# A change to a kernel

A Trainium2 kernel in raw Bass. Each change is traced through the code before it is run; then its result is given, and at the end why.

## The inputs

The reference program's inputs, by name, type and shape:

~~~text
L0_attn_x: float32 [2, 2048, 256]
L0_attn_qkv_w: float32 [768, 256]
L0_attn_qkv_b: float32 [768]
L0_attn_out_w: float32 [256, 256]
L0_attn_out_b: float32 [256]
L0_ffn_router_w0: float32 [256, 32]
L0_ffn_wg0: float32 [32, 256, 128]
L0_ffn_wu0: float32 [32, 256, 128]
L0_ffn_wd0: float32 [32, 128, 256]
L0_ffn_router_w1: float32 [256, 32]
L0_ffn_wg1: float32 [32, 256, 128]
L0_ffn_wu1: float32 [32, 256, 128]
L0_ffn_wd1: float32 [32, 128, 256]
L1_attn_Wq: float32 [256, 256]
L1_attn_Wk: float32 [256, 256]
L1_attn_Wv: float32 [256, 256]
L1_attn_Wb: float32 [256, 16]
L1_attn_Wg: float32 [256, 16]
L1_attn_Wo: float32 [256, 256]
L1_attn_bo: float32 [256]
L1_attn_ln1_g: float32 [256]
L1_attn_ln1_b: float32 [256]
L1_attn_ln2_g: float32 [256]
L1_attn_ln2_b: float32 [256]
L1_attn_w1: float32 [256, 1024]
L1_attn_b1: float32 [1024]
L1_attn_w2: float32 [1024, 256]
L1_attn_b2: float32 [256]
L1_ffn_norm_g: float32 [256]
L1_ffn_norm_b: float32 [256]
L1_ffn_slot_g: float32 [256]
L1_ffn_slot_b: float32 [256]
L1_ffn_scale: float32 [1]
L1_ffn_slot_embeds: float32 [16, 64, 256]
L1_ffn_Wg: float32 [16, 256, 512]
L1_ffn_bg: float32 [16, 512]
L1_ffn_Wu: float32 [16, 256, 512]
L1_ffn_bu: float32 [16, 512]
L1_ffn_Wd: float32 [16, 512, 256]
L1_ffn_bd: float32 [16, 256]
~~~

## The kernel

This version passes the check below. Parts that the changes do not touch are left out, as marked.

~~~python
from contextlib import ExitStack
import numpy as np
import concourse.bass as bass
from concourse import mybir
F32 = mybir.dt.float32
BF16 = mybir.dt.bfloat16
I32 = mybir.dt.int32
U32 = mybir.dt.uint32
ALU = mybir.AluOpType
ACT = mybir.ActivationFunctionType
X = mybir.AxisListType.X
P = 128
D = 256
KD = D // P
B = 2
S = 2048
T = B * S
NT = T // P
ST = S // P
H = 16
HD = D // H
EPS = 1e-5
class Steps:
    def __init__(self, sem, per=1, ahead=2):
        self.sem, self.per, self.ahead = sem, per, ahead
    def prime(self, eng):
        eng.sem_inc(self.sem, self.per * self.ahead)
    def at(self, t, j=None):
        return t * self.per + (self.ahead * self.per + (self.per if j is None else j))
    def before(self, t, back=None):
        back = self.ahead if back is None else back
        return t * self.per + (self.ahead - back + 1) * self.per
class Transfers:
    def __init__(self, sems, per=1, soft=False):
        self.sems, self.per, self.primed, self.ring = sems, per, 0 if soft else 32, len(sems)
    def prime(self, eng):
        for s in self.sems:
            eng.sem_inc(s, 32 * self.per)
    def at(self, t, p):
        step = 32 // self.ring
        return t * (step * self.per) + (self.primed + 32 - step * p) * self.per
# ... lines 42 to 45 left out
    def before(self, t, p):
        step = 32 // self.ring
        return t * (step * self.per) + (32 - step * p) * self.per
def hold(eng, gate):
    eng.sem_inc(gate, 1)
# ... lines 51 to 65 left out
class Semaphores:
# ... lines 67 to 72 left out
    def take(self, name, soft=False):
        if soft:
            return self.lasting.enter_context(self.nc.semaphore(name))
# ... lines 76 to 80 left out
            def _(sp):
                for sem in self.taken:
                    sp.sem_clear(sem)
        self.ctx.close()
        self.taken = []
class Phase:
    def __init__(self, nc, name, sems):
        self.nc, self.name, self.sems, self.ctx = nc, name, sems, ExitStack()
# ... lines 89 to 93 left out
    def sb(self, name, shape, dt=F32):
        return self.ctx.enter_context(self.nc.sbuf_tensor(f"{self.name}_{name}", shape, dt))
    def ps(self, name, shape, dt=F32):
        return self.ctx.enter_context(self.nc.psum_tensor(f"{self.name}_{name}", shape, dt))
    def sem(self, name, soft=False):
        return self.sems.take(f"{self.name}_{name}", soft)
    def steps(self, name, per=1, ahead=2):
        return Steps(self.sem(name), per, ahead)
    def transfers(self, name, per=1, soft=False, ring=2):
        return Transfers([self.sem(f"{name}{p}", soft) for p in range(ring)], per, soft)
# ... lines 104 to 111 left out
        def _(pool):
            pool.memset(ident[:, :], 0.0).then_inc(zeroed, 1)
            pool.wait_ge(zeroed, 1)
            pool.affine_select(out=ident[:, :], in_=ident[:, :], compare_op=ALU.not_equal, fill=1.0,
                               base=0, pattern=[[-1, P]], channel_multiplier=1).then_inc(made, 1)
            pool.wait_ge(made, 1)
GT = 4
GP = GT * P
# ... lines 120 to 141 left out
    both = np.stack([lay(cos), lay(sin)], axis=1)
# ... lines 143 to 166 left out
        gate = ph.sem("gate")
# ... lines 168 to 181 left out
        block = ph.block()
        @block.sync
        def _(sp):
            x_landed.prime(sp)
            sp.dma_start(w_in[:, :, :], qkv_w.rearrange("(c p) d -> p c d", p=P)).then_inc(w_in_landed, 16)
            sp.dma_start(bias[:, :], row_broadcast(qkv_b)).then_inc(consts_in, 16)
            sp.dma_start(rope_sb[:, :, :, :], rope).then_inc(consts_in, 16)
            def load(t, p):
                sp.wait_ge(norm.sem, norm.before(t))
                hold(sp, gate)
                sp.dma_start(x_in[:, p, :, :], x[bass.ds(t * GP, GP), :].rearrange("(n q) c -> q n c", q=P)).then_inc(x_landed.sems[p], 32)
            staged(sp, N, load)
# ... lines 194 to 289 left out
def phase_attention(nc, sems, qk_sb, v_sb, o_sb, ident, ident_bf, zeros, slots_x, slots_y, zeroed):
    PARTS = 3
    PAIRS = 6 * HD
# ... lines 293 to 306 stand in the diff
    UI = ITEMS // CH
    QI = UI // GS
    LEAD = 6
    with Phase(nc, "att", sems) as ph:
        k_stack = ph.sb("k_stack", [P, 2, ST, ROWS], BF16)
        q_stack = ph.sb("q_stack", [P, 2, ST, PAIRS], BF16)
# ... lines 313 to 319 stand in the diff
        sums = ph.sb("sums", [P, NT, H])
        maxes = ph.sb("maxes", [P, 2, ST, CH])
# ... lines 322 to 329 stand in the diff
        set_up = ph.sem("set_up")
# ... lines 331 to 333 left out
        gate = ph.sem("gate")
        turned = ph.steps("turned", KINDS)
        kept = ph.steps("kept", KINDS)
        max_scores = ph.steps("max_scores", ITEMS)
        reduced = ph.steps("reduced", ITEMS)
        max_found = ph.steps("max_found", CH)
# ... lines 340 to 347 stand in the diff
        o_summed = ph.steps("o_summed", CH)
        o_out = ph.steps("o_out", 2 * CH)
        divided = ph.sem("divided")
        block = ph.block()
        def heads(step):
# ... lines 353 to 357 left out
            def rounds(eng):
# ... lines 359 to 362 left out
                    head(h * 2 + 1, h, 1, 2)
# ... lines 364 to 369 stand in the diff
            return (n, p, c + 1) if c + 1 < CH else (n + 1, 1 - p, 0)
        def item(n, p, j, q):
            i = QI * (j + LEAD) + q
            return (n, p, i) if i < ITEMS else (n + 1, 1 - p, i - ITEMS)
        @block.sync
        def _(sp):
            zero_slots(nc, sp, zeros, slots_x, slots_y, zeroed)
            sp.wait_ge(zeroed, 16 * ZEROINGS)
# ... lines 378 to 470 left out
        def _(pe):
# ... lines 472 to 498 left out
            def first_pass(n, p, i):
                tile, c = divmod(i, CH)
                if i == 0:
# ... lines 502 to 530 stand in the diff
                c, g = divmod(j, GS)
                def seek(q):
# ... lines 533 to 542 stand in the diff
                    turn_output(*previous(n, c))
# ... lines 544 to 551 left out
                if g == 3 and (c + 1 < CH or left >= 1):
# ... lines 553 to 565 stand in the diff
                turn_keys(0, 0, g)
# ... lines 567 to 576 left out
        def _(act):
# ... lines 578 to 590 left out
            def keep_output(n, chunk):
                act.wait_ge(pv.sem, pv.at(n, (chunk + 1) * GS))
                act.wait_ge(o_turned.sem, o_turned.at(n, chunk))
                nc.scalar.copy(o_t[:, :], ps_o[:, :]).then_inc(o_kept.sem, 1)
# ... lines 595 to 605 stand in the diff
# ... lines 606 to 622 left out
        def _(v):
# ... lines 624 to 627 left out
            v.memset(k_stack[:, 1, :, PAIRS:ROWS], 1.0).then_inc(set_up, 1)
            v.memset(v_h[:, :, :, HD:VW], 0.0).then_inc(set_up, 1)
            v.wait_ge(set_up, 3)
            v.memset(v_h[:, :, :, HD:HD + 1], 1.0).then_inc(set_up, 1)
# ... lines 632 to 638 stand in the diff
                v.wait_ge(reduced.sem, reduced.at(n, (c + 1) * UI))
                v.wait_ge(max_split.sem, max_split.at(n, 4 * (c - 1)))
                v.tensor_reduce(neg_max[:, c % 2, :], maxes[:, p, c * WT:(c + 1) * WT, :], X, ALU.max,
                                negate=True).then_inc(max_found.sem, 1)
# ... lines 643 to 691 left out
        ps_x = [ph.ps(f"ps_x{k}", [P, GP]) for k in range(KD)]
        ps_y = ph.ps("ps_y", [P, GT, D])
        ps_l = [ph.ps(f"ps_l{i}", [P, GT, 2 * GE]) for i in range(2)]
        gate = ph.sem("gate")
# ... lines 696 to 713 left out
        block = ph.block()
# ... lines 715 to 842 left out
        both = ph.sb("both", [P, NT, GE], BF16)
        before = ph.sb("before", [P, NT + 1, GE], BF16)
# ... lines 845 to 865 left out
        block = ph.block()
# ... lines 867 to 957 left out
        def _(act):
            act.wait_ge(step, n["shifted"])
            nc.scalar.activation(work[:, :, :, :], work[:, :, :, :], ACT.Exp).then_inc(exped, 1)
            nc.scalar.activation(gap[:, :, :, :], gap[:, :, :, :], ACT.Exp).then_inc(exped, 1)
# ... lines 962 to 992 left out
    rows = slots_x.shape[0]
# ... lines 994 to 1019 left out
        gate = ph.sem("gate")
# ... lines 1021 to 1031 left out
        stored = ph.transfers("stored")
        block = ph.block()
# ... lines 1034 to 1058 left out
        def _(pool):
            if g == 0:
                for to in range(G):
                    scatter_tokens(pool, to, xn_sb, pos, slots_x, scattered[to])
                pool.wait_ge(scattered[G - 1], 16 * SCATTERS)
# ... lines 1064 to 1113 left out
        def _(v):
            for s in (h_ready, h_t_ready):
                s.prime(v)
            def multiply(t, p):
                v.wait_ge(silu.sem, silu.at(t))
                v.tensor_tensor(h[:, p % 2, :], gs[:, p % 2, :], ps_g[p % 2][:, HID:2 * HID], ALU.mult).then_inc(h_ready.sem, 1)
            def keep_h(t, p):
                v.wait_ge(h_turned.sem, h_turned.at(t))
                v.tensor_copy(h_t[:, p % 2, :], ps_h[p % 2][:, 0:P]).then_inc(h_t_ready.sem, 1)
            staged(v, N, multiply, keep_h, unroll=2 * GT)
PW = 3 * D + 2 * H
# ... lines 1125 to 1154 left out
        gate = ph.sem("gate")
# ... lines 1156 to 1176 left out
        stored = ph.transfers("stored")
        block = ph.block()
# ... lines 1179 to 1338 left out
CL = 16
NC = T // CL
NCB = S // CL
# ... lines 1342 to 1348 stand in the diff
        qk_in = ph.sb("qk_in", [P, 2, 2 * D])
        k_t = ph.sb("k_t", [P, 2, KD, P])
# ... lines 1351 to 1356 stand in the diff
        set_up = ph.sem("set_up")
        landed = ph.transfers("landed")
        turned = ph.steps("turned")
        kept = ph.steps("kept", 3)
        grams = ph.steps("grams", 2)
# ... lines 1362 to 1367 stand in the diff
        @block.sync
# ... lines 1369 to 1374 stand in the diff
                sp.dma_start(qk_in[:, p, :], proj[bass.ds(t * P, P), 0:2 * D]).then_inc(landed.sems[p], 32)
            def store(t, p):
                sp.wait_ge(selected.sem, selected.at(t))
# ... lines 1378 to 1385 stand in the diff
                s.prime(pe)
            def turn(t, p):
                pe.wait_ge(landed.sems[p], landed.at(t, p))
# ... lines 1389 to 1423 left out
        def _(v):
# ... lines 1425 to 1431 left out
            def select(t, p):
                v.wait_ge(stored.sems[p], stored.before(t, p))
                for pair in range(2):
                    got = ps_g[pair][:, :, 0:256].rearrange("q r (x i) -> q r x i", i=32)
# ... lines 1436 to 1438 left out
                    for i in range(2):
                        v.scalar_tensor_tensor(out[:, p, pair, i], got[:, i, :, CL:2 * CL], halves[:, 1:2], tmp[:, pair, i],
                                               ALU.mult, ALU.add).then_inc(selected.sem, 1)
# ... lines 1442 to 1472 stand in the diff
            return x[r // 2 * S:(r // 2 + 1) * S]
        @block.sync
# ... lines 1475 to 1498 stand in the diff
                    load(r + 1)
# ... lines 1500 to 1564 stand in the diff
                v.memset(t_t[:, :, t, :, t], 1.0).then_inc(t_clear, 1)
# ... lines 1566 to 1581 stand in the diff
    with Phase(nc, "mix", sems) as ph:
        pr = ph.sb("pr", [P, LOADS, PW])
        tp_in = ph.sb("tp_in", [P, LOADS, 2 * H, CL])
        fac_in = ph.sb("fac_in", [P, LOADS, 2, H])
        ends = ph.sb("ends", [P, B, H])
        ends_wide = ph.sb("ends_wide", [P, B, H, HD])
        b_gam = ph.sb("b_gam", [P, 2, H])
# ... lines 1589 to 1596 stand in the diff
        ps_e = ph.ps("ps_e", [P, GP])
        gate = ph.sem("gate")
# ... lines 1599 to 1602 left out
        landed = ph.transfers("landed", 3, ring=LOADS)
        wide_t = ph.steps("wide_t", 2, LOADS)
        wide_p = ph.steps("wide_p", 2, LOADS)
        kv_scaled = ph.steps("kv_scaled", 3, LOADS)
# ... lines 1607 to 1617 stand in the diff
# ... lines 1618 to 1621 left out
        def _(sp):
# ... lines 1623 to 1626 left out
            def load(t, p):
# ... lines 1628 to 1635 left out
                sp.dma_start(pr[:, p, :], proj[bass.ds(t * P, P), :]).then_inc(landed.sems[p], 32)
                sp.dma_start(tp_in[:, p].rearrange("q x t -> q (x t)"),
                             t_p[bass.ds(t * P, P)].rearrange("n a r x -> n (a r x)")).then_inc(landed.sems[p], 32)
# ... lines 1639 to 1654 stand in the diff
            qk_scaled.prime(pool)
            pool.wait_ge(ends_in, 16)
            pool.tensor_copy(ends_wide[:, :, :, :], ends[:, :, :].unsqueeze(3).to_broadcast([P, B, H, HD])).then_inc(ends_wid, 1)
            def wide_of(x):
                return x.unsqueeze(2).to_broadcast([P, H, HD])
            def third(p, i):
                return pr[:, p, i * D:(i + 1) * D].rearrange("q (h d) -> q h d", h=H)
            def scale_kv(t, p):
                beta = pr[:, p, 3 * D:3 * D + H]
# ... lines 1664 to 1670 left out
                pool.tensor_tensor(k_v[:, p % 2, :, 0, :], third(p, 1), wide_of(b_gam[:, p % 2, :]), ALU.mult).then_inc(kv_scaled.sem, 1)
            def scale_qk(t, p):
# ... lines 1673 to 1681 stand in the diff
            for s in (firsts, seconds, turned):
                s.prime(pe)
            pe.wait_ge(ends_wid, 1)
            for i in range(B):
                for half in range(KD):
                    c = (i * KD + half) * P
                    mm = pe.transpose(ps_e[:, c:c + P], ends_wide[:, i, half * HALF:(half + 1) * HALF, :].rearrange("q h d -> q (h d)"), ident[:, :])
            mm.then_inc(ends_turned, 1)
            def first(t, p):
# ... lines 1691 to 1696 stand in the diff
                        own = slice(32 * r, 32 * r + 32)
                        mm = pe.matmul(ps_x[p % 2][own, 32 * h:32 * h + 32], wide[own, p % 2, place(h), :, :].rearrange("q a t -> q (a t)"),
                                       k_v[own, p % 2, h, :, :].rearrange("q a d -> q (a d)"), start=True, stop=True, skip_group_check=True)
                mm.then_inc(firsts.sem, 1)
            def second(t, p):
# ... lines 1702 to 1705 left out
                for h in range(H):
                    for r in range(4):
                        own = slice(32 * r, 32 * r + 32)
                        mm = pe.matmul(ps_y[p % 2][own, 32 * h:32 * h + 32], wide[own, p % 2, H + place(h), :, :].rearrange("q a t -> q (a t)"),
# ... lines 1710 to 1719 stand in the diff
            staged(pe, NT, first, second, turn)
        @block.scalar
        def _(act):
# ... lines 1723 to 1727 left out
            def widen_t(t, p):
                act.wait_ge(landed.sems[p], landed.at(t, p))
                act.wait_ge(firsts.sem, firsts.before(t))
                widen(p, slice(0, H), wide_t)
            def keep_x(t, p):
# ... lines 1733 to 1739 stand in the diff
# ... lines 1740 to 1750 left out
# ... lines 1751 to 1765 stand in the diff
    SETS = B * KD
    with Phase(nc, "chain", sems) as ph:
# ... lines 1768 to 1777 left out
        gate = ph.sem("gate")
        cleared = ph.sem("cleared")
# ... lines 1780 to 1787 left out
        stored = ph.transfers("stored", SETS)
        block = ph.block()
# ... lines 1790 to 1792 left out
        def _(sp):
# ... lines 1794 to 1796 left out
            def load(t, p):
# ... lines 1798 to 1800 left out
                for s in range(SETS):
                    b, half = divmod(s, KD)
                    sp.dma_start(k_in[32 * s:32 * s + CL, p, :, :],
                                 k_end.rearrange("(n t) x -> n t x", t=CL)[bass.ds(t * CB + b * NCB, CB)][:, :, half * P:(half + 1) * P].rearrange("n t x -> t n x")).then_inc(k_landed.sems[p], 32)
            def store(t, p):
# ... lines 1806 to 1808 left out
                for s in range(SETS):
                    b, half = divmod(s, KD)
# ... lines 1811 to 1917 left out
        rows = ph.sb("rows", [P, 4, D])
# ... lines 1919 to 1938 left out
        gate = ph.sem("gate")
# ... lines 1940 to 1964 left out
        block = ph.block()
# ... lines 1966 to 2136 left out
        rows = ph.sb("rows", [P, 2, D])
# ... lines 2138 to 2144 left out
        ps = [ph.ps(f"ps{i}", [P, KD, GP]) for i in range(2)]
        ps_b = ph.ps("ps_b", [P, P])
        gate = ph.sem("gate")
# ... lines 2148 to 2157 left out
        block = ph.block()
        HALVES = JT // GT
        @block.sync
        def _(sp):
            sp.dma_start(se[:, :, :, :].rearrange("q a n c -> q (a n) c"),
                         slot_embeds.rearrange("e s d -> (e s) d").rearrange("(n p) c -> p n c", p=P)).then_inc(consts_in, 16)
            sp.dma_start(rows[:, 0, :], row_broadcast(slot_g)).then_inc(consts_in, 16)
            sp.dma_start(rows[:, 1, :], row_broadcast(slot_b)).then_inc(consts_in, 16)
            sp.dma_start(scale_col[:, :], row_broadcast(scale)).then_inc(consts_in, 16)
            for i, vec in enumerate((bg, bu)):
                sp.dma_start(bias_rows[i * SE * FT:(i + 1) * SE * FT, :], vec.rearrange("e (f p) -> (e f) p", p=P)).then_inc(consts_in, 16)
        @block.scalar
        def _(act):
            fetched.prime(act)
            def fetch(t, p):
                act.wait_ge(turned.sem, turned.before(t))
                hold(act, gate)
                nc.scalar.copy(flat(xs[:, p]), flat(xf_sb[:, bass.ds(t * GT, GT), :])).then_inc(fetched.sem, 1)
            staged(act, N, fetch)
# ... lines 2177 to 2244 left out
        ps = [ph.ps(f"ps{i}", [P, GP]) for i in range(TB)]
        ps_r = [ph.ps(f"ps_r{i}", [P, GP]) for i in range(2)]
        gate = ph.sem("gate")
# ... lines 2248 to 2251 left out
        sums = ph.steps("sums")
# ... lines 2253 to 2256 left out
        stored = ph.transfers("stored", TB)
        block = ph.block()
# ... lines 2259 to 2264 left out
        def _(sp):
            stored.prime(sp)
            def store(t, p, b):
                for i in range(TB):
                    sp.wait_ge(kept.sem, kept.at(t, i + 1))
                    hold(sp, gate)
                    sp.dma_start(logits_t[b * TB + i, bass.ds(t - b * JT, 1), :, :].rearrange("a q c -> q (a c)"),
                                 logit[:, p, i, :]).then_inc(stored.sems[p], 32)
            per_sequence(sp, store)
# ... lines 2274 to 2357 left out
        ps_s = ph.ps("ps_s", [P, KD, NS])
        gate = ph.sem("gate")
# ... lines 2360 to 2365 left out
        sums = ph.steps("sums")
# ... lines 2367 to 2369 left out
        block = ph.block()
# ... lines 2371 to 2451 left out
RING = 4
def load_soft_expert(sp, t, p, buffers, weights, landed):
    for dst, src in zip(buffers, weights):
# ... lines 2455 to 2467 left out
        gate = ph.sem("gate")
# ... lines 2469 to 2475 left out
        block = ph.block()
# ... lines 2477 to 2489 left out
        def _(pool):
            fetched.prime(pool)
            def fetch(t, p):
                pool.wait_ge(hiddens.sem, hiddens.before(t))
                hold(pool, gate)
                pool.tensor_copy(cols[:, p, :, :], bias_cols[:, :, bass.ds(t, 1), :].rearrange("q i a f -> q i (a f)")).then_inc(fetched.sem, 1)
            staged(pool, SE, fetch)
# ... lines 2497 to 2565 left out
        gate = ph.sem("gate")
# ... lines 2567 to 2574 left out
        stored = ph.transfers("stored")
        block = ph.block()
# ... lines 2577 to 2594 left out
        def _(pool):
            widened.prime(pool)
            def widen(t, p):
                pool.wait_ge(spread.sem, spread.before(t))
                hold(pool, gate)
                pool.tensor_copy(wide[:, p, :, :], token_neg_max[:, bass.ds(t * GT, GT)].unsqueeze(2).to_broadcast([P, GT, P])).then_inc(widened.sem, 1)
            staged(pool, N, widen)
# ... lines 2602 to 2657 left out
def two_layers(nc, t, out):
    scratch = {}
    for name, shape in (("slots_x", [G * (SLOTS + P), D]), ("slots_y", [G * (SLOTS + P), D]), ("proj", [T, PW]),
                        ("gram", [T, 2 * H * CL]), ("t_p", [T, 2, 2, LW]), ("factors", [T, 2, H]),
                        ("u_o", [T, 2, D]), ("k_end", [T, D]), ("delta_out", [T, D]), ("logits_t", [NT // GT, JT, P, GP])):
        scratch[name] = nc.dram_tensor(name, shape, F32, kind="Internal").ap()
    slots_x, slots_y, proj, gram, t_p, factors, u_o, k_end, delta_out, logits_t = scratch.values()
# ... lines 2665 to 2668 left out
    with ExitStack() as sems, ExitStack() as whole:
        def held(ctx, name, shape, dt=F32):
            return ctx.enter_context(nc.sbuf_tensor(name, shape, dt))
# ... lines 2672 to 2674 left out
        ident = held(whole, "ident", [P, P])
        ident_bf = held(whole, "ident_bf", [P, P], BF16)
        layer = sems.enter_context(Semaphores(nc, sems))
# ... lines 2678 to 2687 left out
                def _(v):
                    v.tensor_copy(ident_bf[:, :], ident[:, :]).then_inc(set_up, 1)
                    v.memset(zeros[:, :], 0.0).then_inc(set_up, 1)
                    v.wait_ge(set_up, 2)
# ... lines 2692 to 2701 left out
                def _(sp):
                    load_gate_up(sp, w_gu, *experts[0][:2], w_landed[0])
# ... lines 2704 to 2714 left out
        phase_combine(nc, layer, x_sb, z_sb, weight, pos, slots_y, attn1("Wq", "Wk", "Wv"), attn1("Wb", "Wg"),
                      *attn1("ln1_g", "ln1_b"), proj, ident)
# ... lines 2717 to 2724 stand in the diff
            layer.clear()
            phase_chain(nc, layer, w_q, gam_col, halves, u_o, k_end, delta_out, ident)
# ... lines 2727 to 2736 left out
        with ExitStack() as ctx:
# ... lines 2738 to 2740 left out
            landed = Transfers([layer.take(f"soft_landed{p}") for p in range(RING)], 3, soft=True)
            with nc.Block() as block:
                @block.sync
                def _(sp):
                    for e in range(RING):
                        load_soft_expert(sp, e, e, buffers, weights, landed)
# ... lines 2747 to 2771 left out
~~~

## The check

Each version is built for the chip and then run in the instruction-level simulator with its race detector on. The run must end, and the outputs must be finite and agree with the reference within bounds. A version can fail by a data race, a semaphore race, a deadlock, NaN or inf, wrong values, a read of memory that it has not written, or a refusal by the build. The simulator fills memory that was never written with NaN and refuses most reads of bytes that still belong to an earlier tile. The race detector takes semaphore waits and drains, with what follows from them, as order. Queue order serves between TensorE's matmuls and transposes, except in the row-tile case below; on another engine it does not order a compute instruction's write after an earlier compute instruction's read, whatever the distance. It also counts as data races, when nothing orders them, two engines on one PSUM bank and 32-partition quadrant, reads included; two matmuls from different row tiles of one tiling mode into one bank and quadrant; and two Pool instructions in which different Q7 cores both read or both write the same 16 partitions, the cores being counted from each operand's start partition. A wait on an engine's compute instruction covers its earlier compute instructions. Most reads of SBUF or PSUM bytes last written under another tensor's name are refused, padding included.

## Change 1, to the kernel above

~~~diff
--- before.py
+++ after.py
@@ -293,14 +293,14 @@
     ROWS = PAIRS + PARTS
     W = 512
     CH = S // W
-    NH = 2
+    BANKS = 3
     GK = 4
     VW = 32
     STEPS = S // W * (ST // GK)
     GS = ST // GK
     WT = W // P
     TG = 1024 // P
-    RING = 4
+    RING = 2
     SCALE = float(HD) ** -0.5
     KINDS = 4
     ITEMS = ST * CH
@@ -313,7 +313,7 @@
         rest = ph.sb("rest", [P, 2, ST, HD])
         k_t = ph.sb("k_t", [P, 2, S], BF16)
         q_t = ph.sb("q_t", [P, 2, S], BF16)
-        prob = ph.sb("prob", [P, RING, 2, W])
+        prob = ph.sb("prob", [P, RING * GK, W])
         v_h = ph.sb("v_h", [P, 2, ST, VW])
         o_t = ph.sb("o_t", [P, W])
         o_sum = ph.sb("o_sum", [P, 2, WT, HD + 1])
@@ -322,8 +322,8 @@
         neg_max = ph.sb("neg_max", [P, 2, WT])
         max_rest = ph.sb("max_rest", [P, 2, WT])
         max_parts = ph.sb("max_parts", [P, 2, WT, 4], BF16)
-        ps_m = [ph.ps(f"ps_m{i}", [P, W]) for i in range(2)]
-        ps_s = [ph.ps(f"ps_s{i}", [P, 2 * W]) for i in range(NH)]
+        ps_m = [ph.ps(f"ps_m{i}", [P, W]) for i in range(BANKS)]
+        ps_s = [ph.ps(f"ps_s{i}", [P, W]) for i in range(BANKS)]
         ps_o = ph.ps("ps_o", [P, W])
         ps_tro = ph.ps("ps_tr", [P, W])
         ps_tr = ps_tro[:, :].bitcast(BF16)
@@ -340,8 +340,8 @@
         max_split = ph.steps("max_split", 4 * CH)
         max_turned = ph.steps("max_turned", CH)
         max_kept = ph.steps("max_kept", CH)
-        scores = ph.steps("scores", STEPS * NH)
-        expd = ph.steps("expd", STEPS * NH)
+        scores = ph.steps("scores", ITEMS)
+        expd = ph.steps("expd", ITEMS)
         pv = ph.steps("pv", STEPS)
         o_kept = ph.steps("o_kept", CH)
         o_turned = ph.steps("o_turned", CH)
@@ -364,6 +364,13 @@
                 head(2 * H - 2, H - 1, 0, 1)
                 head(2 * H - 1, H - 1, 1, 0)
             return rounds
+        def bank(p, i):
+            return (i + p) % BANKS
+        def freed(p, i):
+            before = i - BANKS
+            if before < 0:
+                before = max(k for k in range(ITEMS - BANKS, ITEMS) if bank(1 - p, k) == bank(p, i)) - ITEMS
+            return before + 1
         def previous(n, c):
             return (n, c - 1) if c else (n - 1, CH - 1)
         def following(n, p, c):
@@ -502,29 +509,28 @@
                     pe.wait_ge(kept.sem, kept.at(n, 3))
                 if i == ITEMS // 2:
                     pe.wait_ge(kept.sem, kept.at(n, 4))
-                pe.wait_ge(reduced.sem, reduced.at(n, i - 1))
-                pe.matmul(ps_m[i % 2][:, :], q_t[0:PAIRS, p, tile * P:(tile + 1) * P],
+                pe.wait_ge(reduced.sem, reduced.at(n, freed(p, i)))
+                pe.matmul(ps_m[bank(p, i)][:, :], q_t[0:PAIRS, p, tile * P:(tile + 1) * P],
                           k_t[0:PAIRS, p, c * W:(c + 1) * W], start=True, stop=True).then_inc(max_scores.sem, 1)
-            def score(n, p, j, half):
+            def score(n, p, j, q):
                 chunk, group = divmod(j, GS)
-                if group == 0 and half == 0:
+                i = j * GK + q
+                if group == 0 and q == 0:
                     pe.wait_ge(max_kept.sem, max_kept.at(n, chunk + 1))
-                pe.wait_ge(expd.sem, expd.at(n, j * NH + half - NH + 1))
-                for i in range(2):
-                    tile = group * GK + half * 2 + i
-                    mm = pe.matmul(ps_s[half][:, i * W:(i + 1) * W], k_t[0:ROWS, p, tile * P:(tile + 1) * P],
-                                   q_t[0:ROWS, p, chunk * W:(chunk + 1) * W], start=True, stop=True)
-                mm.then_inc(scores.sem, 1)
+                pe.wait_ge(expd.sem, expd.at(n, freed(p, i)))
+                tile = group * GK + q
+                pe.matmul(ps_s[bank(p, i)][:, :], k_t[0:ROWS, p, tile * P:(tile + 1) * P],
+                          q_t[0:ROWS, p, chunk * W:(chunk + 1) * W], start=True, stop=True).then_inc(scores.sem, 1)
             def against_v(n, p, j):
                 chunk, group = divmod(j, GS)
                 if j == 0:
                     pe.wait_ge(v_copied.sem, v_copied.at(n))
                 if group == 0:
                     pe.wait_ge(o_kept.sem, o_kept.at(n, chunk))
-                pe.wait_ge(expd.sem, expd.at(n, j * NH + NH))
+                pe.wait_ge(expd.sem, expd.at(n, (j + 1) * GK))
                 for i in range(GK):
                     mm = pe.matmul(ps_o[i * VW:(i + 1) * VW, :], v_h[:, p, group * GK + i, :],
-                                   prob[:, (j * NH + i // 2) % RING, i % 2, :],
+                                   prob[:, (j * GK + i) % (RING * GK), :],
                                    start=(group == 0), stop=(group == GS - 1), skip_group_check=True)
                 mm.then_inc(pv.sem, 1)
             def step(n, h, p, j, left, first):
@@ -533,10 +539,11 @@
                     m, pm, i = item(n, p, j, q)
                     if left >= (1 if j + LEAD >= STEPS else 0):
                         first_pass(m, pm, i)
-                for half in range(NH):
+                for q in range(GK):
                     if left >= 0:
-                        score(n, p, j, half)
-                    seek(half)
+                        score(n, p, j, q)
+                    if q < QI - 1:
+                        seek(q)
                 if g == 1 and not (first and c == 0):
                     if left >= 0:
                         pe.wait_ge(max_kept.sem, max_kept.at(n, c + 1))
@@ -553,13 +560,12 @@
                     if left >= 1 and (c + 1 < CH or left >= 2):
                         pe.wait_ge(kept.sem, kept.at(n + 1, c + 2))
                     turn_max(*following(n, p, c))
-                seek(2)
                 if j:
                     if left >= 0:
                         against_v(n, p, j - 1)
                 elif not first:
                     against_v(n - 1, 1 - p, STEPS - 1)
-                seek(3)
+                seek(QI - 1)
             turn_queries(0, 0, 0)
             for g in range(2):
                 pe.wait_ge(kept.sem, kept.at(0, g + 1))
@@ -595,11 +601,10 @@
             def step(n, h, p, j, left, first):
                 c, g = divmod(j, GS)
                 if left >= 0:
-                    for half in range(NH):
-                        i = j * NH + half
+                    for i in range(j * GK, (j + 1) * GK):
                         act.wait_ge(scores.sem, scores.at(n, i + 1))
-                        act.wait_ge(pv.sem, pv.at(n, j - RING // NH + 1))
-                        nc.scalar.activation(prob[:, i % RING, :, :].rearrange("q a w -> q (a w)"), ps_s[half][:, :],
+                        act.wait_ge(pv.sem, pv.at(n, j - RING + 1))
+                        nc.scalar.activation(prob[:, i % (RING * GK), :], ps_s[bank(p, i)][:, :],
                                              ACT.Exp, scale=SCALE).then_inc(expd.sem, 1)
                 if g == 0 and not (first and c == 0):
                     keep_output(*previous(n, c))
@@ -632,7 +637,7 @@
             def reduce(n, p, i):
                 tile, c = divmod(i, CH)
                 v.wait_ge(max_scores.sem, max_scores.at(n, i + 1))
-                v.tensor_reduce(maxes[:, p, tile, c:c + 1], ps_m[i % 2][:, :], X, ALU.max).then_inc(reduced.sem, 1)
+                v.tensor_reduce(maxes[:, p, tile, c:c + 1], ps_m[bank(p, i)][:, :], X, ALU.max).then_inc(reduced.sem, 1)
                 if i % UI == UI - 1:
                     find_max(n, p, i // UI)
             def find_max(n, p, c):
@@ -1342,7 +1347,7 @@
 HR = H // 2
 LW = HR * CL
 CPT = P // CL
-def phase_gram(nc, sems, proj, gram, halves, ident):
+def phase_gram(nc, sems, proj, gram, factors, decay, gains, halves, ident):
     HC = P // 32
     with Phase(nc, "gram", sems) as ph:
         by_block = ph.sb("by_block", [P, CPT])
@@ -1351,6 +1356,11 @@
         rhs = ph.sb("rhs", [P, 2, 2 * KD, HC, 2, 32])
         tmp = ph.sb("tmp", [P, 2, 2, 8, CL])
         out = ph.sb("out", [P, 2, 2, 2, 8, CL])
+        bg = ph.sb("bg", [P, B, CL, 2 * H])
+        beta = ph.sb("beta", [P, 2, HR, CL])
+        g = ph.sb("g", [P, 2, HR, CL])
+        gam = ph.sb("gam", [P, HR, CL])
+        fac = ph.sb("fac", [P, B, CL, 2, H])
         ps_t = [ph.ps(f"ps_t{i}", [P, 2 * KD, P]) for i in range(2)]
         ps_g = [ph.ps(f"ps_g{i}", [P, 2, GP]) for i in range(2)]
         gate = ph.sem("gate")
@@ -1362,6 +1372,13 @@
         halved = ph.steps("halved", 2)
         selected = ph.steps("selected", 4)
         stored = ph.transfers("stored")
+        bg_in = ph.sem("bg_in")
+        cleared = ph.sem("cleared")
+        gates = ph.steps("gates", 4)
+        decays = ph.steps("decays", 2 * (CL - 1))
+        decayed = ph.steps("decayed", 2)
+        facs = ph.steps("facs", 4)
+        fac_out = ph.sem("fac_out")
         block = ph.block()
         def idle(t, p):
             pass
@@ -1369,6 +1386,8 @@
         def _(sp):
             for s in (landed, stored):
                 s.prime(sp)
+            for b in range(B):
+                sp.dma_start(bg[:, b, :, :], proj[b * S:(b + 1) * S, 3 * D:PW].rearrange("(n t) c -> n t c", t=CL)).then_inc(bg_in, 16)
             def load(t, p):
                 sp.wait_ge(turned.sem, turned.before(t))
                 hold(sp, gate)
@@ -1378,8 +1397,57 @@
                 hold(sp, gate)
                 sp.dma_start(gram[bass.ds(t * P, P), :], out[:, p].rearrange("q a b x i -> q (a b x i)")).then_inc(stored.sems[p], 32)
             staged(sp, NT, load, idle, store)
+            for b in range(B):
+                sp.wait_ge(facs.sem, facs.at(2 * b + 1))
+                sp.dma_start(factors[b * S:(b + 1) * S].rearrange("(n t) a h -> n (t a h)", t=CL),
+                             fac[:, b].rearrange("q t a h -> q (t a h)")).then_inc(fac_out, 16)
             for t in (NT - 2, NT - 1):
                 sp.wait_ge(stored.sems[t % 2], stored.at(t, t % 2))
+            sp.wait_ge(fac_out, 16 * B)
+        @block.gpsimd
+        def _(pool):
+            for s in (gates, decays, decayed, facs):
+                s.prime(pool)
+            pool.memset(decay[:, :, :, :, :], 0.0).then_inc(cleared, 1)
+            pool.memset(gains[:, :, :, :, :], 0.0).then_inc(cleared, 1)
+            pool.wait_ge(cleared, 2)
+            for t in range(CL):
+                pool.memset(decay[:, :, t, :, t], 1.0).then_inc(cleared, 1)
+                pool.memset(gains[:, :, t, :, t], 1.0).then_inc(cleared, 1)
+            pool.wait_ge(bg_in, 16 * B)
+            pool.wait_ge(cleared, 2 + 2 * CL)
+            for r in range(2 * B):
+                b, p = divmod(r, 2)
+                pool.wait_ge(decayed.sem, decayed.before(r))
+                for i in range(2):
+                    own = slice(4 * i, 4 * i + 4)
+                    pool.tensor_copy(g[:, p, own, :].rearrange("q (f e) t -> q f e t", f=2),
+                                     by_head(bg[:, b, :, H:2 * H], p, i)).then_inc(gates.sem, 1)
+                    pool.tensor_copy(beta[:, p, own, :].rearrange("q (f e) t -> q f e t", f=2),
+                                     by_head(bg[:, b, :, 0:H], p, i)).then_inc(gates.sem, 1)
+                pool.wait_ge(gates.sem, gates.at(r))
+                for t in range(1, CL):
+                    if t > 1:
+                        pool.wait_ge(decays.sem, decays.at(r, 2 * (t - 1)))
+                    pool.tensor_tensor(decay[:, r, 0:t, :, t], decay[:, r, 0:t, :, t - 1],
+                                       g[:, p, :, t].unsqueeze(1).to_broadcast([P, t, HR]), ALU.mult).then_inc(decays.sem, 1)
+                    pool.tensor_tensor(gains[:, r, t, :, 0:t], gains[:, r, t - 1, :, 0:t],
+                                       g[:, p, :, t].unsqueeze(2).to_broadcast([P, HR, t]), ALU.mult).then_inc(decays.sem, 1)
+                pool.wait_ge(decays.sem, decays.at(r))
+                pool.wait_ge(facs.sem, facs.before(r, 1))
+                pool.tensor_tensor(gam[:, :, :], decay[:, r, 0, :, :], g[:, p, :, 0:1].to_broadcast([P, HR, CL]),
+                                   ALU.mult).then_inc(decayed.sem, 1)
+                pool.tensor_tensor(gains[:, r, :, :, :], gains[:, r, :, :, :],
+                                   beta[:, p, :, :].rearrange("q h t -> q t h").unsqueeze(3).to_broadcast([P, CL, HR, CL]),
+                                   ALU.mult).then_inc(decayed.sem, 1)
+                pool.wait_ge(decayed.sem, decayed.at(r))
+                for i in range(2):
+                    own = slice(4 * i, 4 * i + 4)
+                    pool.tensor_copy(by_head(fac[:, b, :, 0, :], p, i),
+                                     gam[:, own, :].rearrange("q (f e) t -> q f e t", f=2)).then_inc(facs.sem, 1)
+                    pool.tensor_copy(by_head(fac[:, b, :, 1, :], p, i),
+                                     decay[:, r, :, own, CL - 1].rearrange("q t (f e) -> q f e t", f=2)).then_inc(facs.sem, 1)
+            pool.wait_ge(facs.sem, facs.at(2 * B - 1))
         @block.tensor
         def _(pe):
             for s in (turned, grams):
@@ -1442,31 +1510,16 @@
             staged(v, NT, select)
 def by_head(x, pair, i):
     return x.rearrange("q t (f r s e) -> q t f r s e", f=2, r=2, s=2)[:, :, :, pair, i, :].rearrange("q t f e -> q f e t")
-def phase_lanes(nc, sems, proj, gram, t_p, factors):
+def phase_lanes(nc, sems, gram, decay, gains, t_p):
     ROUNDS = 2 * B
     with Phase(nc, "lanes", sems) as ph:
-        bg = ph.sb("bg", [P, B, CL, 2 * H])
         g_in = ph.sb("g_in", [P, 2, CL, 2, 2, LW // 2])
-        neg_b = ph.sb("neg_b", [P, 2, HR, CL])
-        g = ph.sb("g", [P, 2, HR, CL])
-        decay = ph.sb("decay", [P, 2, CL, HR, CL])
-        gam = ph.sb("gam", [P, 2, HR, CL])
-        a_neg = ph.sb("a_neg", [P, 2, CL, HR, CL])
         prod = ph.sb("prod", [P, (CL - 1) * HR * (CL - 1)])
         t_t = ph.sb("t_t", [P, 2, CL, HR, CL])
-        p_t = ph.sb("p_t", [P, 2, CL, HR, CL])
-        fac = ph.sb("fac", [P, B, CL, 2, H])
-        bg_in = ph.sem("bg_in")
-        decay_clear = ph.sem("decay_clear")
         t_clear = ph.sem("t_clear")
         landed = ph.transfers("landed")
-        gates = ph.steps("gates", 4)
-        decays = ph.steps("decays", CL)
-        a_negs = ph.steps("a_negs", 2)
-        p_ts = ph.steps("p_ts")
+        sums = ph.steps("sums", 2)
         t_ts = ph.steps("t_ts", 2 * (CL - 1))
-        facs = ph.steps("facs", 4)
-        fac_out = ph.sem("fac_out")
         stored = ph.transfers("stored", 2)
         block = ph.block()
         def rows(x, r):
@@ -1475,24 +1528,18 @@
         def _(sp):
             for s in (landed, stored):
                 s.prime(sp)
-            for b in range(B):
-                sp.dma_start(bg[:, b, :, :], proj[b * S:(b + 1) * S, 3 * D:PW].rearrange("(n t) c -> n t c", t=CL)).then_inc(bg_in, 16)
             def load(r):
                 p = r % 2
-                sp.wait_ge(p_ts.sem, p_ts.before(r))
+                sp.wait_ge(sums.sem, sums.before(r))
                 sp.dma_start(g_in[:, p].rearrange("q t r a x -> q t (r a x)"),
                              rows(gram, r).rearrange("(n t) c -> n t c", t=CL)[:, :, p * 2 * LW:(p + 1) * 2 * LW]).then_inc(landed.sems[p], 32)
             def store(r):
                 p = r % 2
                 dst = rows(t_p, r).rearrange("(n t) a r x -> n t a r x", t=CL)
-                sp.wait_ge(p_ts.sem, p_ts.at(r))
-                sp.dma_start(dst[:, :, 1, p, :], p_t[:, p].rearrange("q j h t -> q j (h t)")).then_inc(stored.sems[p], 32)
+                sp.wait_ge(sums.sem, sums.at(r))
+                sp.dma_start(dst[:, :, 1, p, :], decay[:, r].rearrange("q j h t -> q j (h t)")).then_inc(stored.sems[p], 32)
                 sp.wait_ge(t_ts.sem, t_ts.at(r))
                 sp.dma_start(dst[:, :, 0, p, :], t_t[:, p].rearrange("q j h t -> q j (h t)")).then_inc(stored.sems[p], 32)
-                if p:
-                    sp.wait_ge(facs.sem, facs.at(r))
-                    sp.dma_start(rows(factors, r).rearrange("(n t) a h -> n (t a h)", t=CL),
-                                 fac[:, r // 2].rearrange("q t a h -> q (t a h)")).then_inc(fac_out, 16)
             load(0)
             for r in range(ROUNDS):
                 if r + 1 < ROUNDS:
@@ -1500,65 +1547,10 @@
                 store(r)
             for r in (ROUNDS - 2, ROUNDS - 1):
                 sp.wait_ge(stored.sems[r % 2], stored.at(r, r % 2))
-            sp.wait_ge(fac_out, 16 * B)
-        @block.scalar
-        def _(act):
-            for s in (gates, facs):
-                s.prime(act)
-            act.wait_ge(bg_in, 16 * B)
-            for r in range(ROUNDS):
-                b, p = divmod(r, 2)
-                act.wait_ge(decays.sem, decays.before(r))
-                act.wait_ge(a_negs.sem, a_negs.before(r))
-                for i in range(2):
-                    own = slice(4 * i, 4 * i + 4)
-                    nc.scalar.copy(g[:, p, own, :].rearrange("q (f e) t -> q f e t", f=2),
-                                   by_head(bg[:, b, :, H:2 * H], p, i)).then_inc(gates.sem, 1)
-                    nc.scalar.mul(neg_b[:, p, own, :].rearrange("q (f e) t -> q f e t", f=2),
-                                  by_head(bg[:, b, :, 0:H], p, i), -1.0).then_inc(gates.sem, 1)
-                act.wait_ge(decays.sem, decays.at(r))
-                for i in range(2):
-                    own = slice(4 * i, 4 * i + 4)
-                    nc.scalar.copy(by_head(fac[:, b, :, 0, :], p, i),
-                                   gam[:, p, own, :].rearrange("q (f e) t -> q f e t", f=2)).then_inc(facs.sem, 1)
-                    nc.scalar.copy(by_head(fac[:, b, :, 1, :], p, i),
-                                   decay[:, p, :, own, CL - 1].rearrange("q t (f e) -> q f e t", f=2)).then_inc(facs.sem, 1)
-        @block.gpsimd
-        def _(pool):
-            for s in (decays, a_negs, p_ts):
-                s.prime(pool)
-            pool.memset(decay[:, :, :, :, :], 0.0).then_inc(decay_clear, 1)
-            pool.wait_ge(decay_clear, 1)
-            for t in range(CL):
-                pool.memset(decay[:, :, t, :, t], 1.0).then_inc(decay_clear, 1)
-            pool.wait_ge(decay_clear, 1 + CL)
-            for r in range(ROUNDS):
-                p = r % 2
-                pool.wait_ge(gates.sem, gates.at(r))
-                pool.wait_ge(facs.sem, facs.before(r))
-                for t in range(1, CL):
-                    if t > 1:
-                        pool.wait_ge(decays.sem, decays.at(r, t - 1))
-                    pool.tensor_tensor(decay[:, p, 0:t, :, t], decay[:, p, 0:t, :, t - 1],
-                                       g[:, p, :, t].unsqueeze(1).to_broadcast([P, t, HR]), ALU.mult).then_inc(decays.sem, 1)
-                pool.wait_ge(decays.sem, decays.at(r, CL - 1))
-                pool.tensor_tensor(gam[:, p, :, :], decay[:, p, 0, :, :], g[:, p, :, 0:1].to_broadcast([P, HR, CL]),
-                                   ALU.mult).then_inc(decays.sem, 1)
-                two = decay[:, p].rearrange("q j (r h) t -> q j r (h t)", r=2)
-                pool.wait_ge(landed.sems[p], landed.at(r, p))
-                pool.wait_ge(t_ts.sem, t_ts.before(r))
-                pool.tensor_tensor(a_neg[:, p].rearrange("q j (r h) t -> q j r (h t)", r=2), g_in[:, p, :, :, 0, :], two,
-                                   ALU.mult).then_inc(a_negs.sem, 1)
-                pool.wait_ge(a_negs.sem, a_negs.at(r, 1))
-                flat_a = a_neg[:, p].rearrange("q j h t -> q j (h t)")
-                pool.tensor_tensor(flat_a, flat_a, neg_b[:, p].rearrange("q h t -> q (h t)").unsqueeze(1).to_broadcast([P, CL, LW]),
-                                   ALU.mult).then_inc(a_negs.sem, 1)
-                pool.wait_ge(stored.sems[p], stored.before(r, p))
-                pool.tensor_tensor(p_t[:, p].rearrange("q j (r h) t -> q j r (h t)", r=2), g_in[:, p, :, :, 1, :], two,
-                                   ALU.mult).then_inc(p_ts.sem, 1)
         @block.vector
         def _(v):
             t_ts.prime(v)
+            sums.prime(v)
             v.memset(t_t[:, :, :, :, :], 0.0).then_inc(t_clear, 1)
             v.wait_ge(t_clear, 1)
             for t in range(CL):
@@ -1566,16 +1558,19 @@
             v.wait_ge(t_clear, 1 + CL)
             for r in range(ROUNDS):
                 p = r % 2
-                v.wait_ge(a_negs.sem, a_negs.at(r))
+                v.wait_ge(landed.sems[p], landed.at(r, p))
                 v.wait_ge(stored.sems[p], stored.before(r, p))
+                for a, scale in ((0, gains), (1, decay)):
+                    two = scale[:, r].rearrange("q j (r h) t -> q j r (h t)", r=2)
+                    v.tensor_tensor(two, g_in[:, p, :, :, a, :], two, ALU.mult).then_inc(sums.sem, 1)
+                v.wait_ge(sums.sem, sums.at(r))
                 for t in range(1, CL):
                     v.wait_ge(t_ts.sem, t_ts.at(r, 2 * (t - 1)))
                     terms = prod[:, 0:t * HR * t].rearrange("q (i h j) -> q i h j", i=t, h=HR)
-                    v.tensor_tensor(terms, t_t[:, p, 0:t, :, 0:t],
-                                    a_neg[:, p, 0:t, :, t].rearrange("q j h -> q h j").unsqueeze(1).to_broadcast([P, t, HR, t]),
+                    v.tensor_tensor(terms, t_t[:, p, 0:t, :, 0:t], gains[:, r, t, :, 0:t].unsqueeze(1).to_broadcast([P, t, HR, t]),
                                     ALU.mult).then_inc(t_ts.sem, 1)
                     v.wait_ge(t_ts.sem, t_ts.at(r, 2 * t - 1))
-                    v.tensor_reduce(t_t[:, p, 0:t, :, t], terms, X, ALU.add).then_inc(t_ts.sem, 1)
+                    v.tensor_reduce(t_t[:, p, 0:t, :, t], terms, X, ALU.add, negate=True).then_inc(t_ts.sem, 1)
 def phase_mix(nc, sems, proj, t_p, factors, halves, w_q, gam_col, u_o, k_end, ident):
     LOADS = 4
     HALF = H // 2
@@ -1589,8 +1584,9 @@
         wide = ph.sb("wide", [P, 2, 2 * H, 2, CL])
         k_v = ph.sb("k_v", [P, 2, H, 2, HD])
         q_gam = ph.sb("q_gam", [P, 2, H, HD])
-        k_out = ph.sb("k_out", [P, 2, H, HD])
-        nat = ph.sb("nat", [P, 2, 4, H, HD])
+        k_out = ph.sb("k_out", [P, LOADS, H, HD])
+        nat = ph.sb("nat", [P, 2, 3, H, HD])
+        u_y = ph.sb("u_y", [P, LOADS, 2, H, HD])
         ps_x = [ph.ps(f"ps_x{i}", [P, GP]) for i in range(2)]
         ps_y = [ph.ps(f"ps_y{i}", [P, GP]) for i in range(2)]
         ps_t = [ph.ps(f"ps_t{i}", [P, GP]) for i in range(2)]
@@ -1607,11 +1603,12 @@
         qk_scaled = ph.steps("qk_scaled", 2, LOADS)
         firsts = ph.steps("firsts")
         x_kept = ph.steps("x_kept", 2)
+        u_kept = ph.steps("u_kept")
         seconds = ph.steps("seconds")
         y_kept = ph.steps("y_kept", 2)
         turned = ph.steps("turned")
         w_q_kept = ph.steps("w_q_kept", KD)
-        stored = ph.transfers("stored", 2)
+        stored = ph.transfers("stored", 2, ring=LOADS)
         block = ph.block()
         def idle(t, p):
             pass
@@ -1639,16 +1636,18 @@
                 sp.dma_start(fac_in[:, p].rearrange("q a h -> q (a h)"),
                              factors[bass.ds(t * P, P)].rearrange("n a h -> n (a h)")).then_inc(landed.sems[p], 32)
             def store(t, p):
+                sp.wait_ge(u_kept.sem, u_kept.at(t))
+                hold(sp, gate)
                 sp.wait_ge(y_kept.sem, y_kept.at(t))
                 hold(sp, gate)
                 sp.dma_start(u_o[bass.ds(t * P, P)].rearrange("n a x -> n (a x)"),
-                             nat[:, p % 2, 1:3].rearrange("q a h d -> q (a h d)")).then_inc(stored.sems[p % 2], 32)
+                             u_y[:, p].rearrange("q a h d -> q (a h d)")).then_inc(stored.sems[p], 32)
                 sp.wait_ge(qk_scaled.sem, qk_scaled.at(t))
                 hold(sp, gate)
-                sp.dma_start(k_end[bass.ds(t * P, P), :], k_out[:, p % 2].rearrange("q h d -> q (h d)")).then_inc(stored.sems[p % 2], 32)
+                sp.dma_start(k_end[bass.ds(t * P, P), :], k_out[:, p].rearrange("q h d -> q (h d)")).then_inc(stored.sems[p], 32)
             staged(sp, NT, load, idle, idle, idle, idle, store, unroll=LOADS)
-            for t in (NT - 2, NT - 1):
-                sp.wait_ge(stored.sems[t % 2], stored.at(t, t % 2))
+            for t in range(NT - LOADS, NT):
+                sp.wait_ge(stored.sems[t % LOADS], stored.at(t, t % LOADS))
         @block.gpsimd
         def _(pool):
             kv_scaled.prime(pool)
@@ -1673,9 +1672,9 @@
                 pool.wait_ge(y_kept.sem, y_kept.before(t))
                 hold(pool, gate)
                 pool.tensor_tensor(q_gam[:, p % 2, :, :], third(p, 0), wide_of(fac_in[:, p, 0, :]), ALU.mult).then_inc(qk_scaled.sem, 1)
-                pool.wait_ge(stored.sems[p % 2], stored.before(t, p % 2))
-                hold(pool, gate)
-                pool.tensor_tensor(k_out[:, p % 2, :, :], third(p, 1), wide_of(fac_in[:, p, 1, :]), ALU.mult).then_inc(qk_scaled.sem, 1)
+                pool.wait_ge(stored.sems[p], stored.before(t, p))
+                hold(pool, gate)
+                pool.tensor_tensor(k_out[:, p, :, :], third(p, 1), wide_of(fac_in[:, p, 1, :]), ALU.mult).then_inc(qk_scaled.sem, 1)
             staged(pool, NT, scale_kv, scale_qk, unroll=LOADS)
         @block.tensor
         def _(pe):
@@ -1691,6 +1690,7 @@
                 pe.wait_ge(wide_t.sem, wide_t.at(t))
                 pe.wait_ge(kv_scaled.sem, kv_scaled.at(t))
                 pe.wait_ge(x_kept.sem, x_kept.before(t))
+                pe.wait_ge(u_kept.sem, u_kept.before(t))
                 hold(pe, gate)
                 for h in range(H):
                     for r in range(4):
@@ -1710,10 +1710,10 @@
                                        nat[own, p, 0:2, h, :], start=True, stop=True, skip_group_check=True)
                 mm.then_inc(seconds.sem, 1)
             def turn(t, p):
-                pe.wait_ge(y_kept.sem, y_kept.at(t))
+                pe.wait_ge(y_kept.sem, y_kept.at(t, 1))
                 pe.wait_ge(w_q_kept.sem, w_q_kept.before(t))
                 for half in range(KD):
-                    for i, a in enumerate((0, 3)):
+                    for i, a in enumerate((0, 2)):
                         c = (half * 2 + i) * P
                         mm = pe.transpose(ps_t[p % 2][:, c:c + P], nat[:, p, a, half * HALF:(half + 1) * HALF, :].rearrange("q h d -> q (h d)"), ident[:, :])
                 mm.then_inc(turned.sem, 1)
@@ -1733,7 +1733,6 @@
                 act.wait_ge(seconds.sem, seconds.before(t))
                 widen(p, slice(H, 2 * H), wide_p)
                 act.wait_ge(firsts.sem, firsts.at(t))
-                act.wait_ge(stored.sems[p % 2], stored.before(t, p % 2))
                 act.wait_ge(turned.sem, turned.before(t))
                 for a in range(2):
                     nc.scalar.copy(nat[:, p % 2, a, :, :], ps_x[p % 2].rearrange("q (h a d) -> q h a d", a=2, d=HD)[:, :, a, :]).then_inc(x_kept.sem, 1)
@@ -1751,15 +1750,19 @@
         @block.vector
         def _(v):
             y_kept.prime(v)
+            u_kept.prime(v)
+            def keep_u(t, p):
+                v.wait_ge(firsts.sem, firsts.at(t))
+                v.wait_ge(stored.sems[p], stored.before(t, p))
+                v.tensor_copy(u_y[:, p, 0, :, :], ps_x[p % 2].rearrange("q (h a d) -> q h a d", a=2, d=HD)[:, :, 1, :]).then_inc(u_kept.sem, 1)
             def keep_y(t, p):
                 got = ps_y[p % 2].rearrange("q (h a d) -> q h a d", a=2, d=HD)
                 v.wait_ge(seconds.sem, seconds.at(t))
                 v.wait_ge(qk_scaled.sem, qk_scaled.at(t, 1))
-                v.wait_ge(stored.sems[p], stored.before(t, p))
                 v.wait_ge(turned.sem, turned.before(t))
-                v.tensor_tensor(nat[:, p, 3, :, :], got[:, :, 0, :], q_gam[:, p % 2, :, :], ALU.subtract).then_inc(y_kept.sem, 1)
-                v.tensor_copy(nat[:, p, 2, :, :], got[:, :, 1, :]).then_inc(y_kept.sem, 1)
-            staged(v, NT, keep_y)
+                v.tensor_tensor(nat[:, p % 2, 2, :, :], got[:, :, 0, :], q_gam[:, p % 2, :, :], ALU.subtract).then_inc(y_kept.sem, 1)
+                v.tensor_copy(u_y[:, p, 1, :, :], got[:, :, 1, :]).then_inc(y_kept.sem, 1)
+            staged(v, NT, keep_u, keep_y, unroll=LOADS)
 CB = 4
 def phase_chain(nc, sems, w_q, gam_col, halves, u_o, k_end, o_dram, ident):
     N = NCB // CB
@@ -2717,8 +2720,11 @@
         layer.clear()
         with ExitStack() as ctx:
             halves = held(ctx, "halves", [P, 2])
-            phase_gram(nc, layer, proj, gram, halves, ident)
-            phase_lanes(nc, layer, proj, gram, t_p, factors)
+            with ExitStack() as lanes:
+                decay = held(lanes, "decay", [P, 2 * B, CL, HR, CL])
+                gains = held(lanes, "gains", [P, 2 * B, CL, HR, CL])
+                phase_gram(nc, layer, proj, gram, factors, decay, gains, halves, ident)
+                phase_lanes(nc, layer, gram, decay, gains, t_p)
             w_q = held(ctx, "w_q", [P, KD, NC, 2, CL])
             gam_col = held(ctx, "gam_col", [P, KD, NC])
             phase_mix(nc, layer, proj, t_p, factors, halves, w_q, gam_col, u_o, k_end, ident)
~~~

### Trace

1. Inventory, in diff order.
   - Attention constants: `BANKS = 3`, `RING = 2`. `prob` becomes `[P, 8, W]`, `ps_m` and `ps_s` three banks each. `scores` and `expd` count `ITEMS` per head; new `bank` and `freed`.
   - Attention PE, Act and DVE: single-bank scores, `seek(2)` moved earlier, indices through `bank`.
   - Gram: new `bg`, `beta`, `g`, `gam`, `fac`, seven semaphores, a Pool program that fills `decay` and `gains`, and a store of `factors`.
   - Lanes: Act and Pool programs removed; DVE scales `gains` and `decay` in place, then builds `t_t` with `negate=True`.
   - Mix: `k_out` and `stored` in rings of 4, `nat` with 3 planes, new `u_y`, `u_kept` and `keep_u`, waits moved.
   - Caller: `decay` and `gains` held over gram and lanes.

2. Attention banks. `W = 512` fp32 is 2 KiB, so 3 + 3 + `ps_o` + `ps_tr` = 8 banks, the whole PSUM. `CH` = 4, `ITEMS` = 64, `GS` = 4, `QI` = 4.

3. Does `freed` name the right last user across heads? For p=0 after p=1: i=0 has bank 0, and among k = 61, 62, 63 `(k+1)%3` gives 2, 0, 1, so k=62 and `freed` = -1. `reduced.at(n, -1)` = 64n+127, which is 63 items of the previous head. i=1 gives 0, i=2 gives -2. For p=1 after p=0: i=0 has bank 1, k=61, giving -2; i=1 gives -1, i=2 gives 0. Middle: i=30 gives 28, so item 27 is finished, and it has the same bank. Last: i=63 gives 61, item 60. For n=0 the target of the first three items is at most 128, which the priming covers. The reuse is guarded for `ps_m` by `reduced` and for `ps_s` by `expd`.

4. `prob`: step j writes slots `(j%2)*4+q` after `pv.at(n, j-1)`, so step j-2 has been consumed. j=0 waits for the previous head's steps 0..14, and step 14 is the last user of slots 0..3. `against_v` waits for `(j+1)*GK` exps. This closes.

5. Can the finer `expd` wait lock? `score` q=3 of step j needs the exp of q=0 in step j, which needs `pv` through j-2, issued in PE step j-1. `keep_output` in Act step j-1 needs `against_v(j-2)`, also in PE step j-1. `seek(2)` now needs only item q=3 of the previous step, which `seek(1)` formerly required. The rest of Act's step is in lines left out, so the printed lines show no cycle.

6. Gram Pool program. `cleared` reaches 2 before the diagonals, then 34 before the rounds. t=1 reads `decay[:, r, 0:1, :, 0]`, a diagonal one. t=8 waits for 14 increments of the round; t=15 waits for 28; then `decays.at(r)` takes all 30. Every read of a value that Pool wrote has a wait, as the Trainium skill's GPSIMD page asks where different Q7 cores are concerned. `gates` of round 2 overwrites `g[:, 0]` after `decayed.before(2)` = 6 = 4 primed + 2. `gam` is single, and `facs.before(r, 1)` = 4r+8 waits for all previous rounds. All operands are SBUF, with at most three free dims.

7. `factors`: SP waits for `facs.at(1)` = 16 and `facs.at(3)` = 24 against 8 primed + 4 per round, then for `fac_out` = 32. `fac[:, 0]` is read while `fac[:, 1]` is written, disjoint bytes. `bg` is guarded by `bg_in` 32.

8. Lanes values. The old `a_neg[j, h, t]` was gram·decay·(-beta_t). Now `gains[t, h, j]` is the decay from j to t times beta_t, times `g_in[t, h, j]`. The old use had rows j and columns t; the a=0 half appears to be a key-key product, which is symmetric, though its matmul lines are left out. The minus returns through `negate=True`, and a sum gives the same result wherever the negation falls. The p half keeps its old indices with `decay`. Shapes: (16, 2, 64) on all three operands, then `[P, t, 8, t]`.

9. Lanes order. `sums` primed 4: load(0) needs 2, load(1) needs 4, load(2) needs 6, so `g_in[0]` has been read. The DVE waits for `sums.at(r)` before it reads `gains`; SP waits for it before storing `decay[:, r]`. `stored` per 2 gives 64 at r=0 and 128 at r=2, which protects `t_t`. The final waits on both `stored` semaphores cover all four rounds before `decay` is freed.

10. Space. Lanes: before, 4096+32768+1024+1024+16384+1024+16384+7200+16384+16384+4096 = 116768 B; after, 65536+32768+7200+16384 = 121888 B. Gram grows by about 74.5 KiB, mostly the held pair. The rest of the layer's holdings is not printed, so no total forms.

11. Mix, `u_y` and `stored`. Slot p of 4 is rewritten after `stored.before(t, p)` in `keep_u`; `keep_y` of the same t follows `keep_u` of t on the DVE, so that wait also protects plane 1. SP waits for `u_kept.at(t)` and `y_kept.at(t)` before it stores. `k_out[:, p]` has its own `stored.sems[p]` wait. `turn` reads planes 0 and 2; `y_kept.at(t, 1)` covers plane 2, the first of the two increments. These close.

12. Mix, who reads `ps_x[p % 2]` for one t? PE's `first(t)` writes it and increments `firsts`. Act's `keep_x` runs `act.wait_ge(firsts.sem, firsts.at(t))`, then `turned.before(t)`, then two `nc.scalar.copy` calls from `ps_x[p % 2]`. The new DVE `keep_u` runs `v.wait_ge(firsts.sem, firsts.at(t))`, then `stored.before`, then `v.tensor_copy(u_y..., ps_x[p % 2]...)`. Both read the same 2 KiB bank over all 128 partitions.

13. Is there an order between those reads? t=0: both wait for `firsts.at(0)` = 3; `turned.before(0)` = 1 is primed and `stored.before(0, 0)` is primed, so neither waits for the other. t=10: Act's further wait is on turn 8 and the DVE's is on store 6; both end in older work. t=31 is the same with 29 and 27. `keep_x` has no wait on `u_kept`, and `keep_u` none on `x_kept`. PE's added `u_kept.before(t)` protects only the later overwrite. A preceding `keep_y` waits for older `seconds`, which depend on `x_kept` of older t only. The strided halves do not help: the Trainium skill's PSUM page says ScalarE and VectorE reads on one bank and quadrant collide even at disjoint columns. Nothing closes this.

14. Forecast. Attention, gram and lanes trace clean on the printed lines, with an unformed SBUF total and hidden Act lines as small residual risks. The unordered Act and DVE reads of one `ps_x` bank exist for every t on every schedule, and the check counts reads as bank conflicts. A data race in the mix phase is the expected first failure.

Verdict before the run: it fails with a data race (chance of passing: 5 in 100).

### Result

The version failed with a data race.

~~~text
PsumBankConflict: PSUM bank conflict (core 0): Activation READ(mix_ps_x0) and the earlier DVE READ(mix_ps_x0) both use PSUM bank 0, partitions 0-31, and nothing orders them: the earlier instruction is DVE instruction #3999 and engine Activation is only synchronized with DVE instructions through #3998.
Prior Instruction I-14159 : DVE TensorCopy wait:S[mix_stored0]>=64 out=[dt.float32@mix_u_y_set:[[2048, 128], [1, 256]]] in=[dt.float32@mix_ps_x0_set+16:[[512, 128], [32, 16], [1, 16]]]  update:S[mix_u_kept]++1
Current Instruction I-13950 : ACT TensorCopy wait:S[mix_turned]>=1 out=[dt.float32@mix_nat_set:[[1536, 128], [1, 256]]] in=[dt.float32@mix_ps_x0_set:[[512, 128], [32, 16], [1, 16]]]  update:S[mix_x_kept]++1
~~~

## Trying a fix

Steps 12 and 13 found this fault: DVE instruction #3999, waiting on `mix_stored0`, is `keep_u`, while the Activation read of `mix_ps_x0`, waiting on `mix_turned`, is `keep_x`. A repair can order them, by a wait on `x_kept` in `keep_u`.

~~~diff
--- before.py
+++ after.py
@@ -1754,4 +1754,5 @@
             def keep_u(t, p):
                 v.wait_ge(firsts.sem, firsts.at(t))
+                v.wait_ge(x_kept.sem, x_kept.at(t))
                 v.wait_ge(stored.sems[p], stored.before(t, p))
                 v.tensor_copy(u_y[:, p, 0, :, :], ps_x[p % 2].rearrange("q (h a d) -> q h a d", a=2, d=HD)[:, :, 1, :]).then_inc(u_kept.sem, 1)
~~~

`x_kept.at(t)` counts both Activation copies of t, so the DVE read follows them, and the next matmuls into that bank already wait for `x_kept` and `u_kept`. The new risk is a cycle: `keep_x(t)` needs `turned` of t-2, hence `y_kept` of t-2, which DVE should issue before `keep_u(t)`. `staged` is left out, so that order is only likely. A later fault hidden by this one is the larger risk. Chance of passing: 80 in 100.

The patched version passed the check.

The pass confirms that the missing order between the two `ps_x` reads was the fault, and that the added wait locks nothing. The patched version was not run on a chip. It is a cure. It gives up the freedom of either read to go first; A wait for `u_kept.at(t)` in `keep_x` would order the two reads the other way round; that was not run.

## Why change 1 failed

The rule is in the check and on the Trainium skill's PSUM page: two engines on one bank and quadrant conflict, reads included.

In the kernel before the change only Act read `ps_x`. The store took the u plane from `nat`, and `stored.before` in `keep_x` guarded it.

A chip can be harmed: the PSUM page measured ScalarE-read with VectorE-read on one bank and quadrant raising `PSUM_COLLISION`, with mostly wrong data read when the streams overlap. This kernel on a chip: not run.

The trace in hindsight. Steps 12 and 13 decided it, and both hold: they named the two readers and looked for a wait between them.

Step 5 rested partly on left-out Act lines. Step 8 took the symmetry of the key-key half from left-out matmul lines, and step 10 could form no SBUF total. The patched version keeps the attention, gram and lanes changes and passes. This settles those three doubts for the simulator and the build: no deadlock, values within bounds, and enough space. It settles nothing about a chip. The trace named no second fault, and the run showed none.

To carry over. When a change brings a second engine to a PSUM bank and quadrant, even only to read, look for an order between the two accesses, by a direct wait or through a chain of waits. A shared wait on the matmul, a guard on the overwrite, or disjoint columns of the bank does not order them.
